# A change to a kernel

A Trainium2 kernel in raw Bass. Each change is traced through the code before it is run; then its result is given, and at the end why.

## The inputs

The reference program's inputs, by name, type and shape:

~~~text
x: float32 [4, 512, 512]
fside_BxS2xS2_0: float32 [4, 512, 512]
ctx_1024: float32 [4, 512, 256]
L0_ffn_gate_w: float32 [8, 512]
L0_ffn_w1: float32 [8, 512, 2048]
L0_ffn_b1: float32 [8, 2048]
L0_ffn_w2: float32 [8, 2048, 512]
L0_ffn_b2: float32 [8, 512]
~~~

## The kernel

This version passes the check below. Parts that the changes do not touch are left out, as marked.

~~~python
from contextlib import ExitStack
import concourse.bass as bass
from concourse import mybir
ALU = mybir.AluOpType
ACT = mybir.ActivationFunctionType
F32 = mybir.dt.float32
F32R = mybir.dt.float32r
BF16 = mybir.dt.bfloat16
U32 = mybir.dt.uint32
AX = mybir.AxisListType
ds = bass.ds
P = 128
# ... lines 13 to 28 left out
):
    B, T, D = x.shape
    O = gate_up.shape[1]
    I = ctx_w.shape[2]
    E, _, DFF = w1.shape
    TOPK = 2
    TT = T // P
    KD = D // P
    KI = I // P
# ... lines 38 to 53 stand in the diff
            return stack.enter_context(nc.sbuf_tensor(name, shape, dt))
        def sem(name):
            return ctx.enter_context(nc.semaphore(name))
        def each(name):
            return [sem(f"{name}{b}") for b in range(B)]
        slot = [ctx.enter_context(nc.psum_tensor(f"slot{i}", [P, 2, 512], F32)) for i in range(4)]
# ... lines 60 to 70 stand in the diff
        SLOTS = [uses.split() for uses in SLOT_USES]
        ALL_DRAINED = [len(uses) for uses in SLOTS]
        def place(use):
            for i, uses in enumerate(SLOTS):
# ... lines 75 to 82 stand in the diff
        neg_half = sb("neg_half", [P, 4])
        half = sb("half", [P, 4])
        euler = sb("euler", [P, TOPK * NT])
        gwt_hi = sb("gwt_hi", [P, KD, E], F32R)
        gwt_lo = sb("gwt_lo", [P, KD, E], F32R)
# ... lines 88 to 95 left out
        lk = sb("lk", [P, TOPK, NT])
        lmax = sb("lmax", [P, NT])
        lsub = sb("lsub", [P, TOPK, NT])
        lexp = sb("lexp", [P, TOPK, NT])
# ... lines 100 to 116 stand in the diff
        var_e = [batch_sb(f"var_e{c}_", [P, TT]) for c in (1, 2)]
        rstd = [batch_sb(f"rstd{c}_", [P, TT]) for c in (1, 2)]
        nmean = [batch_sb(f"nmean{c}_", [P, TT]) for c in (1, 2)]
        nmr = [batch_sb(f"nmr{c}_", [P, TT]) for c in (1, 2)]
        peak = [batch_sb("peak_x", [P, 2, KD]), batch_sb("peak_a", [P, 2, KI])]
        clip = batch_sb("clip", [P, 2, KD])
        crec = batch_sb("crec", [P, KD])
        ratio = batch_sb("ratio", [P, KD])
        sroot = batch_sb("sroot", [P, KD])
        smooth = batch_sb("smooth", [P, 2, KD])
# ... lines 127 to 149 stand in the diff
        filled = [sem(f"filled{i}") for i in range(4)]
        drained = [sem(f"drained{i}") for i in range(4)]
        dve_link = sem("dve_link")
        pool_link = sem("pool_link")
        gwt_ps, gwt_ready = sem("gwt_ps"), sem("gwt_ready")
        var_ready, rstd_ready, nmr_ready = each("var_ready"), each("rstd_ready"), each("nmr_ready")
        xn_ready, xn2_ready = each("xn_ready"), each("xn2_ready")
        ratio_ready, root_ready, smooth_ready = each("ratio_ready"), each("root_ready"), each("smooth_ready")
        srow_ready, wmul_ready = each("srow_ready"), each("wmul_ready")
# ... lines 159 to 178 stand in the diff
            sp.dma_start(gw_rows, gate_w).then_inc(gw_load, 16)
            def load_x(b):
                sp.dma_start(res[:, b * TT:(b + 1) * TT, :], x_v[b]).then_inc(x_load[b], 16)
            def load_w(b):
                sp.dma_start(wv[b][:, :, :], wt_v[b]).then_inc(w_load[b], 16)
# ... lines 184 to 191 left out
            for b in range(B):
                sp.dma_start(cv[b][:, :, :], cx_v[b]).then_inc(c_load[b], 16)
            sp.wait_ge(top_ready, 1)
# ... lines 195 to 228 stand in the diff
            for j in range(TT):
                sp.wait_ge(y_free, before + (B - 1) * TT + j + 1)
                sp.dma_start(out_v[B - 1, :, j, :], res[:, (B - 1) * TT + j, :]).then_inc(stored, 16)
            sp.wait_ge(stored, 16 * (B - 1 + TT))
        @block.gpsimd
        def _(pool):
            g = nc.gpsimd
            g.memset(ident[:, :], 0.0).then_inc(pool_link, 1)
# ... lines 237 to 321 left out
            add_residual(2, 1)
            add_residual(3, 0)
# ... lines 324 to 332 stand in the diff
            pe.wait_ge(consts_ready, 1)
            pe.wait_ge(gw_load, 16)
            for k in range(KD):
                last = t.transpose(bank[7][:, k * E:(k + 1) * E], gw_rows[:, k * P:(k + 1) * P], ident[0:E, 0:E])
            last.then_inc(gwt_ps, 1)
            pe.wait_ge(gwt_ready, 1)
            def fill(use):
                i, n = place(use)
                if n:
                    pe.wait_ge(drained[i], n)
                return slot[i], filled[i]
            def emptied(use):
                i, n = place(use)
                pe.wait_ge(drained[i], n + 1)
            def raw_weight(b, h):
                pe.wait_ge(w_load[b], 16)
                ps, full = fill(f"w.{b}.{h}")
                for k in range(H):
                    for j in range(OT):
                        at = (H * h + k) * P
                        last = t.transpose(ps[:, k, j * P:(j + 1) * P], wv[b][:, j, at:at + P], ident[:, :])
                last.then_inc(full, 1)
            def raw_context(b):
# ... lines 356 to 360 left out
                last.then_inc(full, 1)
# ... lines 362 to 387 left out
            def rounded_w(b, c, h):
# ... lines 389 to 395 left out
                last.then_inc(full, 1)
            def scale_row(b, c):
# ... lines 398 to 401 left out
                last.then_inc(full, 1)
            def product(b, c, h):
# ... lines 404 to 408 left out
                for j in range(H):
                    at = (H * h + j) * P
                    for k in range(n):
                        last = t.matmul(ps[:, j, :], xq[b][:, k, at:at + P], wq[b][:, k, :],
                                        start=(k == 0), stop=(k == n - 1))
                last.then_inc(full, 1)
            def gated(b):
                ps, full = fill(f"a.{b}")
                for j in range(TT):
                    pe.wait_ge(a_ready[b], j + 1)
                    for k in range(KI):
                        last = t.transpose(ps[:, k, j * P:(j + 1) * P], xv[b][:, j, k * P:(k + 1) * P], ident[:, :])
                last.then_inc(full, 1)
            def normed2(b, h):
                ps, full = fill(f"y.{b}.{h}")
                for j in range(TT):
                    pe.wait_ge(xn2_ready[b], j + 1)
                    for k in range(H):
                        at = (H * h + k) * P
# ... lines 428 to 442 stand in the diff
                ps, full = fill("e")
                t.matmul(ps[:, 0, 0:E], logit_sum[:, 0:1].to_broadcast([E, P]), ident[0:E, 0:E],
                         start=True, stop=True).then_inc(full, 1)
            def logit_columns():
                for i in range(4):
                    pe.wait_ge(drained[i], ALL_DRAINED[i])
                for n in range(NT):
                    last = t.transpose(bank[3][:, n * E:(n + 1) * E],
                                       wsc_row[n // TT][0:E, n % TT * P:(n % TT + 1) * P], ident[0:E, 0:E])
                last.then_inc(logcol_ps, 1)
# ... lines 453 to 541 left out
            normed2(3, 1)
            router(2)
# ... lines 544 to 595 stand in the diff
            def normalise(b, c):
                act.wait_ge(nmr_ready[b], c)
                for j in range(TT):
                    s.activation(xv[b][:, j, :], res[:, b * TT + j, :], ACT.Identity, bias=nmr[c - 1][b][:, j:j + 1],
                                 scale=rstd[c - 1][b][:, j:j + 1]).then_inc(xn_ready[b] if c == 1 else xn2_ready[b], 1)
            sums = [0]
            def summed(ins):
                sums[0] += 1
                ins.then_inc(mom_link, 1)
                act.wait_ge(mom_link, sums[0])
            def moments(b, c):
                act.wait_ge(x_load[b], 16)
                for j in range(TT):
                    ins = s.activation(xv[b][:, j, :], res[:, b * TT + j, :], ACT.Identity,
# ... lines 610 to 612 left out
                for j in range(TT):
                    ins = s.activation(xv[b][:, j, :], res[:, b * TT + j, :], ACT.Square,
                                       bias=nmean[0][b][:, j:j + 1], accum_out=mv[b][:, j, 1:2])
# ... lines 616 to 618 left out
            def drain(use):
                i, n = place(use)
                act.wait_ge(filled[i], n + 1)
                return slot[i], drained[i]
            def keep_smooth_row(b, c):
                n = D if c == 1 else I
                ps, _ = drain(f"r{c}.{b}")
                s.copy(rows[b][:, 0:n], ps[:, 1, 0:n]).then_inc(srow_ready[b], 1)
            def round_x(b, c):
                n = D if c == 1 else I
                act.wait_ge(xscale_ready[b], c)
                for j in range(TT):
                    v = xv[b][:, j, 0:n]
                    s.activation(v, v, ACT.Copy, bias=ROUND, scale=rscale[b][:, 0, j:j + 1]).then_inc(xr_ready[b], 1)
            def integers_x(b, c, h):
                act.wait_ge(wmul_ready[b], OT * c)
                ps, empty = drain(f"xq{c}.{b}.{h}" if c == 1 else f"xq2.{b}")
                s.activation(xq[b][:, H * h:H * h + H, :], ps[:, :, :], ACT.Copy, bias=-ROUND).then_inc(empty, 1)
            def integers_w(b, c, h):
                ps, empty = drain(f"wq{c}.{b}.{h}" if c == 1 else f"wq2.{b}")
                s.activation(wq[b][:, H * h:H * h + H, :], ps[:, :, :], ACT.Copy, bias=-ROUND).then_inc(empty, 1)
            def keep_scale_row(b, c):
                ps, empty = drain(f"s{c}.{b}")
                s.copy(wsc_row[b][:, :], ps[:, 0, :]).then_inc(empty, 1)
            def gate(b, h):
                i, n = place(f"p1.{b}.{h}")
# ... lines 645 to 662 stand in the diff
            moments(1, 1)
            normalise(0, 1)
# ... lines 665 to 713 left out
            integers_x(1, 2, 0)
            gate(3, 1)
# ... lines 716 to 723 stand in the diff
            keep_scale_row(2, 2)
            keep_logits(0)
            round_x(3, 2)
            keep_scale_row(3, 2)
# ... lines 728 to 772 stand in the diff
            chain = [0]
            def link(ins):
                chain[0] += 1
                ins.then_inc(dve_link, 1)
                dve.wait_ge(dve_link, chain[0])
# ... lines 778 to 780 left out
            v.tensor_tensor(gwt_lo[:, :, :], g_ps, gwt_hi[:, :, :].bitcast(F32), ALU.subtract).then_inc(gwt_ready, 1)
            def drain(use):
                i, n = place(use)
                dve.wait_ge(filled[i], n + 1)
                return slot[i], drained[i]
            def emptied(use):
                i, n = place(use)
                dve.wait_ge(drained[i], n + 1)
            def moments(b, c):
# ... lines 790 to 800 left out
                v.tensor_scalar(var_e[c - 1][b][:, :], mv[b][:, :, 1], LN_EPS, None, ALU.add).then_inc(var_ready[b], 1)
# ... lines 802 to 837 left out
            def smooth_x(b, c):
                n = D if c == 1 else I
                dve.wait_ge(srow_ready[b], c)
                ps, empty = drain(f"r{c}.{b}")
                row = ps[:, 0:1, 0:n].to_broadcast([P, TT, n])
                m = xv[b][:, :, 0:n]
                v.tensor_tensor(m, m, row, ALU.mult).then_inc(empty, 1)
# ... lines 845 to 849 left out
            def dequant(b, c, h):
                emptied(f"s{c}.{b}")
                ps, empty = drain(f"p{c}.{b}.{h}")
                dst = xv[b] if c == 1 else wv[b]
                for j in range(H):
                    ins = v.scalar_tensor_tensor(out=dst[:, H * h + j, :], in0=ps[:, j, :],
                                                 scalar=scale[b][:, 0, H * h + j:H * h + j + 1], in1=wsc_row[b][:, :],
# ... lines 857 to 867 stand in the diff
                v.tensor_reduce(logit_sum[:, :], logit_part[:, :], AX.X, ALU.add).then_inc(sum_ready, 1)
                ps, empty = drain("e")
                v.tensor_copy(sum_row[:, :], ps[:, 0, 0:E]).then_inc(empty, 1)
# ... lines 871 to 873 left out
            def pick_logits():
# ... lines 875 to 880 left out
                for k in range(TOPK):
                    link(v.tensor_tensor(picked[:, :, :], cols,
                                         onehot[:, k:k + 1, :].to_broadcast([P, NT, E]), ALU.mult))
                    link(v.tensor_reduce(lk[:, k, :], picked[:, :, :], AX.X, ALU.add))
# ... lines 885 to 897 stand in the diff
            amax_w(1, 0)
# ... lines 899 to 972 left out
            keep_lo(2, 1)
# ... lines 974 to 1030 stand in the diff
def kernel(**inputs):
    import numpy as np
# ... lines 1033 to 1036 left out
    for name in _INS:
        a = np.ascontiguousarray(inputs[name])
        arrays[f"in_{name}"] = a
        args.append(nc.dram_tensor(f"in_{name}", a.shape, mybir.dt.from_np(a.dtype), kind="ExternalInput").ap())
    args.append(nc.dram_tensor("out_x", _OUT, F32, kind="ExternalOutput").ap())
# ... lines 1042 to 1044 left out
~~~

## The check

Each version is built for the chip and then run in the instruction-level simulator with its race detector on. The run must end, and the outputs must be finite and agree with the reference within bounds. A version can fail by a data race, a semaphore race, a deadlock, NaN or inf, wrong values, a read of memory that it has not written, or a refusal by the build. The simulator fills memory that was never written with NaN and refuses most reads of bytes that still belong to an earlier tile. The race detector takes semaphore waits and drains, with what follows from them, as order. Queue order serves between TensorE's matmuls and transposes, except in the row-tile case below; on another engine it does not order a compute instruction's write after an earlier compute instruction's read, whatever the distance. It also counts as data races, when nothing orders them, two engines on one PSUM bank and 32-partition quadrant, reads included; two matmuls from different row tiles of one tiling mode into one bank and quadrant; and two Pool instructions in which different Q7 cores both read or both write the same 16 partitions, the cores being counted from each operand's start partition. A wait on an engine's compute instruction covers its earlier compute instructions. Most reads of SBUF or PSUM bytes last written under another tensor's name are refused, padding included.

## Change 1, to the kernel above

~~~diff
--- before.py
+++ after.py
@@ -38,16 +38,17 @@
     OT = O // P
     H = KD // 2
     NT = B * TT
-    FT = 4
-    GROUPS = DFF // (FT * P)
-    PAIRS = TOPK * GROUPS // 2
+    FW = 2 * P
+    EP = DFF // FW
+    PAIRS = TOPK * EP
+    NU = PAIRS * 2
     assert O == 2 * I and T == 512 and D == 512 and OT == TT == KD == 4
     x_v = x.rearrange("b (p j) d -> b p j d", j=TT)
     out_v = out.rearrange("b (p j) d -> b p j d", j=TT)
     wt_v = gate_up.rearrange("b (j p) d -> b p j d", p=P)
     cx_v = ctx_w.rearrange("b (j p) i -> b p j i", p=P)
-    w1_v = w1.rearrange("e (k p) (u f) -> e u p k f", p=P, f=P)
-    w2_v = w2.rearrange("e (u f) d -> e u f d", f=P)
+    w1_v = w1.rearrange("e (k p) (u f) -> e u p k f", p=P, f=FW)
+    w2_v = w2.rearrange("e (u r f) d -> e u f r d", r=2, f=P)
     b1_v = b1.rearrange("e (u f) -> e u f", f=P)
     with ExitStack() as ctx:
         def sb(name, shape, dt=F32, stack=ctx):
@@ -60,11 +61,11 @@
         bank = [slot[i // 2][:, i % 2, :] for i in range(8)]
         SLOT_USES = (
             ("w.3.0 c.1 x.2.1 p1.0.1 wq1.1.0 x.3.1 a.0 r1.3 p1.2.1 s1.3 wq1.3.0 xq1.3.1 p1.3.0 wq2.1 c.3 a.3 xq2.2 "
-             "r2.3 s2.3 wq2.3 p2.3.0 y.1.1 y.2.1 r.2 "),
+             "r2.3 s2.3 wq2.3 p2.3.0 y.1.1 y.2.1 r.2 e "),
             ("w.2.0 w.3.1 x.2.0 xq1.0.0 wq1.0.0 x.3.0 wq1.1.1 xq1.2.0 xq1.2.1 wq1.2.1 c.2 wq1.3.1 xq2.1 p2.1.0 "
-             "y.0.0 wq2.2 r.0 p2.2.1 p2.3.1 y.1.0 y.2.0 "),
+             "y.0.0 wq2.2 r.0 p2.2.1 p2.3.1 y.1.0 y.2.0 r.3 "),
             ("w.0.1 w.1.0 x.0.1 x.1.1 w.2.1 s1.0 r1.1 xq1.1.0 xq1.1.1 s1.1 p1.1.0 wq1.2.0 s1.2 p1.2.0 xq2.0 s2.0 "
-             "p2.0.0 a.2 s2.1 p2.1.1 xq2.3 r.1 y.3.1 r.3 e "),
+             "p2.0.0 a.2 s2.1 p2.1.1 xq2.3 r.1 y.3.1 "),
             ("w.0.0 w.1.1 x.0.0 x.1.0 r1.0 c.0 xq1.0.1 wq1.0.1 p1.0.0 r1.2 p1.1.1 r2.0 xq1.3.0 a.1 wq2.0 r2.1 "
              "p2.0.1 p1.3.1 r2.2 y.0.1 s2.2 p2.2.0 y.3.0 "),
         )
@@ -75,8 +76,11 @@
                 if use in uses:
                     return i, uses.index(use)
         res = sb("res", [P, NT, D])
-        xt_hi = sb("xt_hi", [P, KD, B * T], F32R)
-        xt_lo = sb("xt_lo", [P, KD, B * T], F32R)
+        N_OP = 14
+        B11H, B11L, B21H, B21L, B22H, B22L, T1H, T1L, T3H, T3L, T2H, T2L, T4L, T4H = range(N_OP)
+        HI_AT = ((B11H, B21H), (T1L, B22H))
+        LO_AT = ((B11L, B21L), (T3L, B22L))
+        FULL_AT = ((T2H, T4H), (T1H, T3H))
         ident = sb("ident", [P, P])
         ones = sb("ones", [P, P])
         iota8 = sb("iota8", [P, E])
@@ -100,17 +104,18 @@
         lden = sb("lden", [P, NT])
         lrec = sb("lrec", [P, NT])
         rw = sb("rw", [P, PAIRS, NT])
-        b1_rows = sb("b1_rows", [TOPK * GROUPS * FT, P])
+        b1_rows = sb("b1_rows", [NU, P])
         gelu_warm = sb("gelu_warm", [P, 1])
-        b1_col = sb("b1_col", [P, TOPK * GROUPS * FT])
+        b1_col = sb("b1_col", [P, NU])
+        b1_now = sb("b1_now", [P, 2])
         early = ExitStack()
         def batch_sb(name, shape, dt=F32):
             return [sb(f"{name}{b}", shape, dt, early) for b in range(B)]
+        xf = [sb(f"xf{tp}", [P, N_OP, H * T], F32, early) for tp in range(2)]
+        def part(tp, i, n=1):
+            return xf[tp][:, i:i + n, :].rearrange("p o t -> p (o t)")
         wv = batch_sb("wv", [P, OT, D])
         cv = batch_sb("cv", [P, OT, I])
-        xq = batch_sb("xq", [P, KD, T], BF16)
-        xv = batch_sb("xv", [P, TT, D])
-        wq = batch_sb("wq", [P, KD, O], BF16)
         wsc_row = batch_sb("wsc_row", [P, O])
         stats = batch_sb("stats", [P, TT, 6])
         mv = batch_sb("mv", [P, TT, 2])
@@ -127,23 +132,40 @@
         rmax = batch_sb("rmax", [P, 2, TT])
         scale = batch_sb("scale", [P, 2, TT])
         rscale = batch_sb("rscale", [P, 2, TT])
-        rows = [xq[b][:, :, :].bitcast(F32).rearrange("p k t -> p (k t)") for b in range(B)]
         gw_rows = wsc_row[0][0:E, :]
+        XV_AT = ((B11H, 2), (B21H, 2), (B22H, 2), (T2L, 2))
+        XQ_AT = (T2H, T1H, T3H, T2L)
+        WQ_AT = (T4H, T1L, T3L, T4L)
+        xv = [part(1, i, n).rearrange("p (j d) -> p j d", j=TT) for i, n in XV_AT]
+        rows = [part(0, i) for i in XQ_AT]
+        xq = [part(0, i).bitcast(BF16).rearrange("p (k t) -> p k t", k=KD) for i in XQ_AT]
+        wq = [part(0, i).bitcast(BF16).rearrange("p (k o) -> p k o", k=KD) for i in WQ_AT]
         early.close()
-        raw1 = sb("raw1", [P, FT, KD, P])
-        raw2 = sb("raw2", [P, FT, D])
-        w1_hi, w1_lo, w2_hi, w2_lo = [], [], [], []
-        def weight_set(h):
-            w1_hi.append(sb(f"w1_hi{h}", [P, FT, KD, P], F32R))
-            w1_lo.append(sb(f"w1_lo{h}", [P, FT, KD, P], F32R))
-            w2_hi.append(sb(f"w2_hi{h}", [P, FT, D], F32R))
-            w2_lo.append(sb(f"w2_lo{h}", [P, FT, D], F32R))
-        weight_set(0)
-        hid = [sb(f"hid{h}", [P, T]) for h in range(2)]
-        h_hi = [sb(f"h_hi{h}", [P, T], F32R) for h in range(2)]
-        h_lo = [sb(f"h_lo{h}", [P, T], F32R) for h in range(2)]
+        xo = [sb(f"xo{tp}", [P, N_OP, H, T], F32R) for tp in range(2)]
+        def whole(tp, i):
+            return xo[tp][:, i, :, :].rearrange("p k t -> p (k t)")
+        raw1 = sb("raw1", [P, KD, FW])
+        raw2 = sb("raw2", [P, 2, D])
+        ssum = sb("ssum", [P, 4, H, P])
+        a_hi = sb("a_hi", [P, 7, H, P], F32R)
+        a_lo = sb("a_lo", [P, 7, H, P], F32R)
+        w2_hi = sb("w2_hi", [P, 2, D], F32R)
+        w2_lo = sb("w2_lo", [P, 2, D], F32R)
         b2_row = sb("b2_row", [P, TOPK, D])
-        weight_set(1)
+        h_hi = sb("h_hi", [P, 4, T], F32R)
+        h_lo = sb("h_lo", [P, 4, T], F32R)
+        e1 = sb("e1", [P, T])
+        e2 = sb("e2", [P, T])
+        e3 = sb("e3", [P, T])
+        hid11 = sb("hid11", [P, T])
+        hid = (hid11, e3, e1, e2)
+        def block_a(f, h):
+            return raw1[:, H * h:H * h + H, f * P:f * P + P]
+        A11, A12, A21, A22 = block_a(0, 0), block_a(0, 1), block_a(1, 0), block_a(1, 1)
+        S1, S2, S3, S4 = (ssum[:, i, :, :] for i in range(4))
+        A_OF = (A11, S2, A12, S3, S1, A22, S4)
+        T_ORDER = (1, 3, 4, 5)
+        B_OF = ((B11H, B11L), (T2H, T2L), (B21H, B21L), (T3H, T3L), (T1H, T1L), (T4H, T4L), (B22H, B22L))
         consts_ready = sem("consts_ready")
         x_load, w_load, c_load, gw_load = each("x_load"), each("w_load"), each("c_load"), sem("gw_load")
         mom_link = sem("mom_link")
@@ -159,20 +181,24 @@
         xscale_ready, wscale_ready = each("xscale_ready"), each("wscale_ready")
         xr_ready, wr_ready = each("xr_ready"), each("wr_ready")
         silu_ready, a_ready, res_added = each("silu_ready"), each("a_ready"), each("res_added")
-        hi_ready = each("hi_ready")
+        lo_ready = each("lo_ready")
+        tsum_ready = [sem(f"tsum_ready{tp}") for tp in range(2)]
+        thi_ready = [sem(f"thi_ready{tp}") for tp in range(2)]
+        t_ready = [sem(f"t_ready{tp}") for tp in range(2)]
         sum_ready, top_ready = sem("sum_ready"), sem("top_ready")
         logcol_ps, lsub_ready, lexp_ready = sem("logcol_ps"), sem("lsub_ready"), sem("lexp_ready")
-        raw1_load = [sem(f"raw1_load{s}") for s in range(FT)]
-        raw2_load = [sem(f"raw2_load{s}") for s in range(FT)]
+        raw1_load, raw2_load = sem("raw1_load"), sem("raw2_load")
         b1_load, b2_load = sem("b1_load"), sem("b2_load")
         b1_ps, b1_ready = sem("b1_ps"), sem("b1_ready")
-        raw_in = sem("raw_in")
-        w_hi_ready, w_ready = sem("w_hi_ready"), sem("w_ready")
-        up_ready, hid_ready, h_ready = sem("up_ready"), sem("hid_ready"), sem("h_ready")
+        raw1_in, raw2_in = sem("raw1_in"), sem("raw2_in")
+        sums_ready, a_hi_ready, a_ops_ready = sem("sums_ready"), sem("a_hi_ready"), sem("a_ops_ready")
+        w2_hi_ready, w2_ready, w2_free = sem("w2_hi_ready"), sem("w2_ready"), sem("w2_free")
+        prod_done, e1_ready, comb_ready = sem("prod_done"), sem("e1_ready"), sem("comb_ready")
+        hid_ready, h_ready = sem("hid_ready"), sem("h_ready")
         y_ready, y_free = sem("y_ready"), sem("y_free")
         stored = sem("stored")
-        up_bank, y_bank = bank[0:2], bank[4:8]
-        STEPS = FT * B
+        x_bank, p_bank, w_bank, y_bank = bank[0], bank[1], bank[2], bank[4:8]
+        b1_bank = bank[7][:, 0:NU]
         block = ctx.enter_context(nc.Block())
         @block.sync
         def _(sp):
@@ -195,34 +221,30 @@
             def value_of(k):
                 return sp.value_load(top_i[0:1, k:k + 1], min_val=0, max_val=E - 1)
             expert = [value_of(0)]
-            def load_unit(e, u, s):
-                sp.dma_start(raw1[:, s, :, :], w1_v[ds(e, 1), ds(u, 1)].rearrange("e u p k f -> (e u p) k f")
-                             ).then_inc(raw1_load[s], 16)
-                sp.dma_start(raw2[:, s, :], w2_v[ds(e, 1), ds(u, 1)].rearrange("e u f d -> (e u f) d")
-                             ).then_inc(raw2_load[s], 16)
-            for s in range(FT):
-                load_unit(expert[0], s, s)
-                if s == 1:
-                    expert.append(value_of(1))
-                    for k in range(TOPK):
-                        sp.dma_start(b1_rows[k * GROUPS * FT:(k + 1) * GROUPS * FT, :],
-                                     b1_v[ds(expert[k], 1)].rearrange("e u f -> (e u) f")).then_inc(b1_load, 16)
+            def load_w1(p):
+                sp.dma_start(raw1[:, :, :], w1_v[ds(expert[p // EP], 1), p % EP].rearrange("e p k f -> (e p) k f")
+                             ).then_inc(raw1_load, 16)
+            def load_w2(p):
+                sp.dma_start(raw2[:, :, :], w2_v[ds(expert[p // EP], 1), p % EP].rearrange("e f r d -> (e f) r d")
+                             ).then_inc(raw2_load, 16)
+            load_w1(0)
+            load_w2(0)
+            expert.append(value_of(1))
+            for k in range(TOPK):
+                sp.dma_start(b1_rows[2 * k * EP:2 * (k + 1) * EP, :],
+                             b1_v[ds(expert[k], 1)].rearrange("e u f -> (e u) f")).then_inc(b1_load, 16)
             for k in range(TOPK):
                 sp.dma_start(b2_row[:, k, :], b2[ds(expert[k], 1), :].to_broadcast([P, D])).then_inc(b2_load, 16)
-            for s in range(FT):
-                sp.wait_ge(raw1_load[s], 16)
-                sp.sem_inc(raw_in, 1)
-                sp.wait_ge(raw2_load[s], 16)
-                sp.sem_inc(raw_in, 1)
-            for g in range(1, TOPK * GROUPS):
-                for s in range(FT):
-                    sp.wait_ge(w_ready, 2 * ((g - 1) * FT + s) + 2)
-                    load_unit(expert[g // GROUPS], (g % GROUPS) * FT + s, s)
-                    sp.wait_ge(raw1_load[s], 16 * (g + 1))
-                    sp.sem_inc(raw_in, 1)
-                    sp.wait_ge(raw2_load[s], 16 * (g + 1))
-                    sp.sem_inc(raw_in, 1)
-            before = TT + (TOPK * GROUPS - 1) * NT
+            for p in range(1, PAIRS):
+                sp.wait_ge(a_ops_ready, 7 * p)
+                load_w1(p)
+                sp.wait_ge(w2_ready, 2 * p)
+                load_w2(p)
+                sp.wait_ge(raw1_load, 16 * (p + 1))
+                sp.sem_inc(raw1_in, 1)
+                sp.wait_ge(raw2_load, 16 * (p + 1))
+                sp.sem_inc(raw2_in, 1)
+            before = TT + (PAIRS - 1) * NT
             for b in range(B - 1):
                 sp.wait_ge(y_free, before + (b + 1) * TT)
                 sp.dma_start(out_v[b], res[:, b * TT:(b + 1) * TT, :]).then_inc(stored, 16)
@@ -324,9 +346,74 @@
             add_residual(3, 1)
             inv_std(2, 2)
             inv_std(3, 2)
+            def kept(b, h):
+                slot_i, n = place(f"y.{b}.{h}")
+                pool.wait_ge(drained[slot_i], n + 1)
+            def operand_sums(tp, router_use):
+                even, odd = 2 * tp, 2 * tp + 1
+                slot_i, n = place(router_use)
+                kept(even, 0)
+                kept(odd, 0)
+                pool.wait_ge(filled[slot_i], n + 1)
+                g.tensor_tensor(part(tp, T1L), part(tp, T1H), part(tp, T2H), ALU.subtract).then_inc(tsum_ready[tp], 1)
+                kept(odd, 1)
+                pool.wait_ge(tsum_ready[tp], 1)
+                g.tensor_tensor(part(tp, T2L), part(tp, T3H), part(tp, T1L), ALU.subtract).then_inc(tsum_ready[tp], 1)
+                g.tensor_tensor(part(tp, T3L), part(tp, T3H), part(tp, T1H), ALU.subtract).then_inc(tsum_ready[tp], 1)
+                kept(even, 1)
+                pool.wait_ge(tsum_ready[tp], 2)
+                g.tensor_tensor(part(tp, T4L), part(tp, T4H), part(tp, T2L), ALU.subtract).then_inc(tsum_ready[tp], 1)
+            operand_sums(0, "r.1")
             pool.wait_ge(lsub_ready, TOPK)
             g.tensor_tensor(lexp[:, :, :].rearrange("p k n -> p (k n)"), euler[:, :],
                             lsub[:, :, :].rearrange("p k n -> p (k n)"), ALU.pow).then_inc(lexp_ready, 1)
+            def hid_lo(p, tp, i):
+                pool.wait_ge(hid_ready, 8 + 8 * (2 * p + tp) + 2 * i + 2)
+                g.tensor_tensor(h_lo[:, i, :], hid[i][:, :], h_hi[:, i, :].bitcast(F32), ALU.subtract
+                                ).then_inc(h_ready, 1)
+            def weight_sums(p):
+                pool.wait_ge(raw1_in, p + 1)
+                g.tensor_tensor(S1, A21, A22, ALU.add).then_inc(sums_ready, 1)
+                pool.wait_ge(sums_ready, 4 * p + 5)
+                g.tensor_tensor(S2, S1, A11, ALU.subtract).then_inc(sums_ready, 1)
+                g.tensor_tensor(S3, A11, A21, ALU.subtract).then_inc(sums_ready, 1)
+                pool.wait_ge(sums_ready, 4 * p + 6)
+                g.tensor_tensor(S4, A12, S2, ALU.subtract).then_inc(sums_ready, 1)
+            def weight_lo(p, i):
+                pool.wait_ge(a_hi_ready, 7 * p + 7 + i + 1)
+                g.tensor_tensor(a_lo[:, i, :, :], A_OF[i], a_hi[:, i, :, :].bitcast(F32), ALU.subtract
+                                ).then_inc(a_ops_ready, 1)
+            def down_lo(p, n, f):
+                pool.wait_ge(w2_hi_ready, 2 * p + 2 + n + 1)
+                g.tensor_tensor(w2_lo[:, f, :], raw2[:, f, :], w2_hi[:, f, :].bitcast(F32), ALU.subtract
+                                ).then_inc(w2_ready, 1)
+            def pair(p, first, final):
+                for i in range(4):
+                    hid_lo(p, 0, i)
+                if first:
+                    operand_sums(1, "r.3")
+                if not final:
+                    weight_sums(p)
+                    weight_lo(p, 0)
+                hid_lo(p, 1, 0)
+                if not final:
+                    weight_lo(p, 1)
+                    weight_lo(p, 2)
+                hid_lo(p, 1, 1)
+                if not final:
+                    weight_lo(p, 3)
+                hid_lo(p, 1, 2)
+                hid_lo(p, 1, 3)
+                if not final:
+                    weight_lo(p, 4)
+                    weight_lo(p, 5)
+                    weight_lo(p, 6)
+                    down_lo(p, 0, 1)
+                    down_lo(p, 1, 0)
+            pair(0, True, False)
+            with pool.Fori(1, PAIRS - 1) as p:
+                pair(p, False, False)
+            pair(PAIRS - 1, False, True)
         @block.tensor
         def _(pe):
             t = nc.tensor
@@ -428,15 +515,16 @@
                         last = t.transpose(ps[:, k, j * P:(j + 1) * P], xv[b][:, j, at:at + P], ident[:, :])
                 last.then_inc(full, 1)
             def router(b):
-                emptied(f"y.{b}.0")
-                emptied(f"y.{b}.1")
                 ps, full = fill(f"r.{b}")
-                at, n = b * T, 0
-                for k in range(KD):
-                    for a, v in ((gwt_hi, xt_hi), (gwt_hi, xt_lo), (gwt_lo, xt_hi)):
-                        last = t.matmul(ps[0:E, 0, :], a[:, k, :], v[:, k, at:at + T],
-                                        start=(n == 0), stop=(n == 3 * KD - 1))
-                        n += 1
+                n = 0
+                for h in range(KD // H):
+                    pe.wait_ge(lo_ready[b], h + 1)
+                    hi, lo = HI_AT[b % 2][h], LO_AT[b % 2][h]
+                    for k in range(H):
+                        for a, v in ((gwt_hi, hi), (gwt_hi, lo), (gwt_lo, hi)):
+                            last = t.matmul(ps[0:E, 0, :], a[:, H * h + k, :], xo[b // 2][:, v, k, :],
+                                            start=(n == 0), stop=(n == 3 * KD - 1))
+                            n += 1
                 last.then_inc(full, 1)
             def expert_sums():
                 pe.wait_ge(sum_ready, 1)
@@ -544,52 +632,67 @@
             router(3)
             expert_sums()
             logit_columns()
-            def up(group, h, f, at):
-                pe.wait_ge(w_ready, 2 * (group * FT + f) + 1)
+            def strassen(p, tp, i, dst, start, first):
+                if tp == 0:
+                    pe.wait_ge(a_ops_ready, 7 * p + i + 1)
+                if first and i in T_ORDER:
+                    pe.wait_ge(t_ready[tp], T_ORDER.index(i) + 1)
+                hi, lo = B_OF[i]
                 n = 0
-                for k in range(KD):
-                    for a, v in ((w1_hi, xt_hi), (w1_hi, xt_lo), (w1_lo, xt_hi)):
-                        last = t.matmul(up_bank[f % 2][:, :], a[h][:, f, k, :], v[:, k, ds(at, T)],
-                                        start=(n == 0), stop=(n == 3 * KD - 1))
+                for k in range(H):
+                    for a, v in ((a_hi, hi), (a_hi, lo), (a_lo, hi)):
+                        last = t.matmul(dst, a[:, i, k, :], xo[tp][:, v, k, :], start=(start and n == 0),
+                                        stop=(n == 3 * H - 1), skip_group_check=True)
                         n += 1
-                last.then_inc(up_ready, 1)
-            def down(group, h, f, b):
-                pe.wait_ge(w_ready, 2 * (group * FT + f) + 2)
-                pe.wait_ge(h_ready, group * STEPS + b * FT + f + 1)
+                last.then_inc(prod_done, 1)
+            def down(p, tp, s, i, f, start):
+                q = 2 * p + tp
+                pe.wait_ge(h_ready, 4 + 4 * q + i + 1)
                 for j in range(TT):
-                    if f == 0:
-                        pe.wait_ge(y_free, group * NT + b * TT + j + 1)
+                    if start:
+                        pe.wait_ge(y_free, 8 * q + TT * s + j + 1)
                     n = 0
                     for a, v in ((h_hi, w2_hi), (h_hi, w2_lo), (h_lo, w2_hi)):
-                        last = t.matmul(y_bank[j][:, :], a[f % 2][:, j * P:(j + 1) * P], v[h][:, f, :],
-                                        start=(f == 0 and n == 0), stop=(f == FT - 1 and n == 2),
+                        last = t.matmul(y_bank[j][:, :], a[:, i, j * P:(j + 1) * P], v[:, f, :],
+                                        start=(start and n == 0), stop=(not start and n == 2),
                                         skip_group_check=True)
                         n += 1
-                    if f == FT - 1:
+                    if not start:
                         last.then_inc(y_ready, 1)
-            def pair_of_groups(p, final):
-                for h in range(2):
-                    group = 2 * p + h
-                    with pe.Fori(0, B - 1) as b:
-                        for f in range(FT):
-                            if f < FT - 1:
-                                up(group, h, f + 1, b * T)
-                            else:
-                                up(group, h, 0, b * T + T)
-                            down(group, h, f, b)
-                    for f in range(FT):
-                        if f < FT - 1:
-                            up(group, h, f + 1, (B - 1) * T)
-                        elif not (final and h):
-                            up(group + 1, 1 - h, 0, 0)
-                        down(group, h, f, B - 1)
-            up(0, 0, 0, 0)
+                return last
+            def pair(p, first, final):
+                for tp in range(2):
+                    q = 2 * p + tp
+                    pe.wait_ge(hid_ready, 8 * q + 2)
+                    strassen(p, tp, 0, x_bank, True, first)
+                    pe.wait_ge(comb_ready, 5 * q + 4)
+                    strassen(p, tp, 1, p_bank, True, first)
+                    pe.wait_ge(e1_ready, q + 1)
+                    strassen(p, tp, 2, x_bank, False, first)
+                    pe.wait_ge(comb_ready, 5 + 5 * q + 1)
+                    strassen(p, tp, 3, p_bank, False, first)
+                    pe.wait_ge(comb_ready, 5 * q + 5)
+                    strassen(p, tp, 4, w_bank, True, first)
+                    pe.wait_ge(comb_ready, 5 + 5 * q + 2)
+                    strassen(p, tp, 5, p_bank, False, first)
+                    pe.wait_ge(comb_ready, 5 + 5 * q + 3)
+                    strassen(p, tp, 6, w_bank, False, first)
+                    if first and tp == 0:
+                        pe.wait_ge(b1_ready, 1)
+                    if tp == 0:
+                        pe.wait_ge(w2_ready, 2 * p + 2)
+                    down(p, tp, 0, 0, 0, True)
+                    down(p, tp, 0, 2, 1, False)
+                    last = down(p, tp, 1, 1, 1, True)
+                    if tp == 1 and not final:
+                        last.then_inc(w2_free, 1)
+                    down(p, tp, 1, 3, 0, False)
             pe.wait_ge(b1_load, 16 * TOPK)
-            t.transpose(bank[2][:, 0:TOPK * GROUPS * FT], b1_rows[:, :],
-                        ident[0:TOPK * GROUPS * FT, 0:TOPK * GROUPS * FT]).then_inc(b1_ps, 1)
-            with pe.Fori(0, PAIRS - 1) as p:
-                pair_of_groups(p, False)
-            pair_of_groups(PAIRS - 1, True)
+            t.transpose(b1_bank, b1_rows[:, :], ident[0:NU, 0:NU]).then_inc(b1_ps, 1)
+            pair(0, True, False)
+            with pe.Fori(1, PAIRS - 1) as p:
+                pair(p, False, False)
+            pair(PAIRS - 1, False, True)
         @block.scalar
         def _(act):
             s = nc.scalar
@@ -645,18 +748,27 @@
                 act.wait_ge(drained[i], n + 1)
                 for j in range(H * h, H * h + H):
                     s.activation(xv[b][:, j, 0:I], xv[b][:, j, 0:I], ACT.Silu).then_inc(silu_ready[b], 1)
-            def keep_hi(b, h):
-                ps, _ = drain(f"y.{b}.{h}")
-                s.copy(xt_hi[:, H * h:H * h + H, b * T:b * T + T], ps[:, :, :]).then_inc(hi_ready[b], 1)
+            def keep_block(b, h):
+                ps, empty = drain(f"y.{b}.{h}")
+                s.copy(xo[b // 2][:, HI_AT[b % 2][h], :, :], ps[:, :, :])
+                s.copy(part(b // 2, FULL_AT[b % 2][h]), ps[:, :, :].rearrange("p k t -> p (k t)")).then_inc(empty, 1)
+            def operand_hi(tp, at, sums):
+                hi, lo = at
+                act.wait_ge(tsum_ready[tp], sums)
+                s.copy(whole(tp, hi), part(tp, lo)).then_inc(thi_ready[tp], 1)
+            def operands_hi(tp):
+                operand_hi(tp, (T2H, T2L), 2)
+                operand_hi(tp, (T3H, T3L), 3)
+                operand_hi(tp, (T1H, T1L), 3)
+                operand_hi(tp, (T4H, T4L), 4)
             def keep_logits(b):
                 ps, empty = drain(f"r.{b}")
                 s.activation(wsc_row[b][0:E, :], ps[0:E, 0, :], ACT.Copy, accum_out=logit_part[:, b:b + 1]
                              ).then_inc(empty, 1)
-            def split_hi(f):
-                act.wait_ge(raw1_load[f], 16)
-                s.copy(w1_hi[0][:, f], raw1[:, f]).then_inc(w_hi_ready, 1)
-                act.wait_ge(raw2_load[f], 16)
-                s.copy(w2_hi[0][:, f], raw2[:, f]).then_inc(w_hi_ready, 1)
+            def weight_hi(i):
+                s.copy(a_hi[:, i, :, :], A_OF[i]).then_inc(a_hi_ready, 1)
+            def down_hi(f):
+                s.copy(w2_hi[:, f, :], raw2[:, f, :]).then_inc(w2_hi_ready, 1)
             act.wait_ge(consts_ready, 1)
             s.preload_act_table(ACT.Silu)
             moments(0, 1)
@@ -716,8 +828,8 @@
             keep_smooth_row(2, 2)
             normalise(0, 2)
             round_x(2, 2)
-            keep_hi(0, 0)
-            keep_hi(0, 1)
+            keep_block(0, 0)
+            keep_block(0, 1)
             integers_x(2, 2, 0)
             integers_w(2, 2, 0)
             keep_smooth_row(3, 2)
@@ -728,45 +840,85 @@
             integers_x(3, 2, 0)
             integers_w(3, 2, 0)
             normalise(1, 2)
-            keep_hi(1, 0)
-            keep_hi(1, 1)
+            keep_block(1, 0)
+            keep_block(1, 1)
             normalise(2, 2)
             normalise(3, 2)
-            keep_hi(2, 0)
-            keep_hi(2, 1)
+            keep_block(2, 0)
+            keep_block(2, 1)
             keep_logits(1)
-            keep_hi(3, 0)
-            keep_hi(3, 1)
+            keep_block(3, 0)
+            keep_block(3, 1)
+            operand_hi(0, (T2H, T2L), 2)
             keep_logits(2)
+            operand_hi(0, (T3H, T3L), 3)
+            operand_hi(0, (T1H, T1L), 3)
+            operand_hi(0, (T4H, T4L), 4)
             keep_logits(3)
-            split_hi(0)
-            for f in range(1, FT):
-                split_hi(f)
             s.activation(gelu_warm[:, :], half[:, 0:1], ACT.Gelu_apprx_tanh)
+            act.wait_ge(raw1_load, 16)
+            weight_hi(0)
+            act.wait_ge(sums_ready, 2)
+            weight_hi(1)
+            weight_hi(2)
+            act.wait_ge(sums_ready, 4)
+            weight_hi(3)
+            weight_hi(4)
+            weight_hi(5)
+            weight_hi(6)
+            act.wait_ge(raw2_load, 16)
+            down_hi(1)
+            down_hi(0)
             act.wait_ge(b1_ps, 1)
-            s.copy(b1_col[:, :], bank[2][:, 0:TOPK * GROUPS * FT]).then_inc(b1_ready, 1)
+            s.copy(b1_col[:, :], b1_bank).then_inc(b1_ready, 1)
             act.wait_ge(b1_ready, 1)
-            def pair_of_groups(p, final):
-                for h in range(2):
-                    group = 2 * p + h
-                    with act.Fori(0, B) as b:
-                        for f in range(FT):
-                            act.wait_ge(up_ready, group * STEPS + b * FT + f + 1)
-                            col = group * FT + f
-                            bias = b1_col[:, ds(col, 1)]
-                            s.activation(hid[f % 2][:, :], up_bank[f % 2][:, :], ACT.Gelu_apprx_tanh,
-                                         bias=bias).then_inc(hid_ready, 1)
-                            s.activation(h_hi[f % 2][:, :], up_bank[f % 2][:, :], ACT.Gelu_apprx_tanh,
-                                         bias=bias).then_inc(hid_ready, 1)
-                            nxt = 1 - h
-                            if f == 2 and not (final and h):
-                                n = (group + 1) * FT + b
-                                act.wait_ge(raw_in, 2 * n + 2)
-                                s.copy(w1_hi[nxt][:, ds(b, 1)], raw1[:, ds(b, 1)]).then_inc(w_hi_ready, 1)
-                                s.copy(w2_hi[nxt][:, ds(b, 1)], raw2[:, ds(b, 1)]).then_inc(w_hi_ready, 1)
-            with act.Fori(0, PAIRS - 1) as p:
-                pair_of_groups(p, False)
-            pair_of_groups(PAIRS - 1, True)
+            def gelu(p, i, f, src):
+                bias = b1_now[:, f:f + 1]
+                s.activation(h_hi[:, i, :], src, ACT.Gelu_apprx_tanh, bias=bias).then_inc(hid_ready, 1)
+                s.activation(hid[i][:, :], src, ACT.Gelu_apprx_tanh, bias=bias).then_inc(hid_ready, 1)
+            def pair(p, first, final):
+                for tp in range(2):
+                    q = 2 * p + tp
+                    refill = tp == 1 and not final
+                    def next_hi(i):
+                        if refill:
+                            act.wait_ge(prod_done, 14 * p + 7 + i + 1)
+                            weight_hi(i)
+                    act.wait_ge(prod_done, 7 * q + 1)
+                    act.wait_ge(h_ready, 4 + 4 * q)
+                    s.copy(e1[:, :], x_bank).then_inc(e1_ready, 1)
+                    if tp == 0:
+                        s.copy(b1_now[:, :], b1_col[:, ds(2 * p, 2)]).then_inc(b1_ready, 1)
+                        act.wait_ge(b1_ready, p + 2)
+                    if refill:
+                        act.wait_ge(sums_ready, 4 * p + 8)
+                    next_hi(0)
+                    act.wait_ge(prod_done, 7 * q + 3)
+                    gelu(p, 0, 0, x_bank)
+                    next_hi(1)
+                    next_hi(2)
+                    act.wait_ge(comb_ready, 5 + 5 * q + 3)
+                    gelu(p, 1, 1, e3[:, :])
+                    next_hi(3)
+                    act.wait_ge(comb_ready, 5 + 5 * q + 4)
+                    gelu(p, 2, 1, e1[:, :])
+                    act.wait_ge(comb_ready, 5 + 5 * q + 5)
+                    gelu(p, 3, 0, e2[:, :])
+                    for i in (4, 5, 6):
+                        next_hi(i)
+                    if first and tp == 0:
+                        operands_hi(1)
+                    if refill:
+                        act.wait_ge(raw2_in, p + 1)
+                        act.wait_ge(w2_free, p + 1)
+                        down_hi(1)
+                        act.wait_ge(y_ready, 16 * p + 16)
+                        down_hi(0)
+            act.sem_inc(hid_ready, 8)
+            pair(0, True, False)
+            with act.Fori(1, PAIRS - 1) as p:
+                pair(p, False, False)
+            pair(PAIRS - 1, False, True)
         @block.vector
         def _(dve):
             v = nc.vector
@@ -857,11 +1009,16 @@
                                                  op0=ALU.mult, op1=ALU.mult)
                 ins.then_inc(empty, 1)
             def keep_lo(b, h):
-                ps, empty = drain(f"y.{b}.{h}")
-                dve.wait_ge(hi_ready[b], h + 1)
-                v.tensor_tensor(xt_lo[:, H * h:H * h + H, b * T:b * T + T], ps[:, :, :],
-                                xt_hi[:, H * h:H * h + H, b * T:b * T + T].bitcast(F32), ALU.subtract
-                                ).then_inc(empty, 1)
+                emptied(f"y.{b}.{h}")
+                tp, p = b // 2, b % 2
+                v.tensor_tensor(whole(tp, LO_AT[p][h]), part(tp, FULL_AT[p][h]),
+                                whole(tp, HI_AT[p][h]).bitcast(F32), ALU.subtract).then_inc(lo_ready[b], 1)
+            def operands_lo(tp):
+                dve.wait_ge(tsum_ready[tp], 4)
+                for n, (hi, lo) in enumerate(((T2H, T2L), (T3H, T3L), (T1H, T1L), (T4H, T4L))):
+                    dve.wait_ge(thi_ready[tp], n + 1)
+                    v.tensor_tensor(whole(tp, lo), part(tp, lo), whole(tp, hi).bitcast(F32), ALU.subtract
+                                    ).then_inc(t_ready[tp], 1)
             def choose_experts():
                 for b in range(B):
                     emptied(f"r.{b}")
@@ -885,13 +1042,27 @@
                 link(v.tensor_tensor(lmax[:, :], lk[:, 0, :], lk[:, 1, :], ALU.max))
                 for k in range(TOPK):
                     v.tensor_tensor(lsub[:, k, :], lk[:, k, :], lmax[:, :], ALU.subtract).then_inc(lsub_ready, 1)
-            def split_lo(f):
-                dve.wait_ge(w_hi_ready, 2 * f + 1)
-                v.tensor_tensor(w1_lo[0][:, f], raw1[:, f], w1_hi[0][:, f].bitcast(F32), ALU.subtract
-                                ).then_inc(w_ready, 1)
-                dve.wait_ge(w_hi_ready, 2 * f + 2)
-                v.tensor_tensor(w2_lo[0][:, f], raw2[:, f], w2_hi[0][:, f].bitcast(F32), ALU.subtract
-                                ).then_inc(w_ready, 1)
+            def weight_lo(i):
+                dve.wait_ge(a_hi_ready, i + 1)
+                v.tensor_tensor(a_lo[:, i, :, :], A_OF[i], a_hi[:, i, :, :].bitcast(F32), ALU.subtract
+                                ).then_inc(a_ops_ready, 1)
+            def weight_sum(n, dst, a, b, op):
+                v.tensor_tensor(dst, a, b, op).then_inc(sums_ready, 1)
+                dve.wait_ge(sums_ready, n)
+            def first_weights():
+                dve.wait_ge(raw1_load, 16)
+                weight_sum(1, S1, A21, A22, ALU.add)
+                weight_sum(2, S2, S1, A11, ALU.subtract)
+                weight_lo(0)
+                weight_sum(3, S3, A11, A21, ALU.subtract)
+                weight_sum(4, S4, A12, S2, ALU.subtract)
+                for i in range(1, 7):
+                    weight_lo(i)
+                dve.wait_ge(raw2_load, 16)
+                for n, f in enumerate((1, 0)):
+                    dve.wait_ge(w2_hi_ready, n + 1)
+                    v.tensor_tensor(w2_lo[:, f, :], raw2[:, f, :], w2_hi[:, f, :].bitcast(F32), ALU.subtract
+                                    ).then_inc(w2_ready, 1)
             dve.sem_inc(y_free, TT)
             amax_w(0, 0)
             amax_w(0, 1)
@@ -974,57 +1145,58 @@
             keep_lo(3, 0)
             keep_lo(3, 1)
             choose_experts()
+            operands_lo(0)
             pick_logits()
-            split_lo(0)
-            for f in range(1, FT):
-                split_lo(f)
+            first_weights()
             dve.wait_ge(lexp_ready, 1)
             link(v.tensor_tensor(lden[:, :], lexp[:, 0, :], lexp[:, 1, :], ALU.add))
             link(v.reciprocal(lrec[:, :], lden[:, :]))
             for p in range(PAIRS):
-                ins = v.tensor_tensor(rw[:, p, :], lexp[:, p * TOPK // PAIRS, :], lrec[:, :], ALU.mult)
+                ins = v.tensor_tensor(rw[:, p, :], lexp[:, p // EP, :], lrec[:, :], ALU.mult)
             link(ins)
-            def pair_of_groups(p, final):
-                for h in range(2):
-                    group = 2 * p + h
-                    last_group = final and h == 1
-                    with dve.Fori(0, B) as b:
-                        for f in range(FT):
-                            step = group * STEPS + b * FT + f
-                            dve.wait_ge(hid_ready, 2 * step + 2)
-                            v.tensor_tensor(h_lo[f % 2][:, :], hid[f % 2][:, :], h_hi[f % 2][:, :].bitcast(F32),
-                                            ALU.subtract).then_inc(h_ready, 1)
-                            nxt = 1 - h
-                            if f == 2 and not last_group:
-                                n = (group + 1) * FT + b
-                                dve.wait_ge(w_hi_ready, 2 * n + 2)
-                                v.tensor_tensor(w1_lo[nxt][:, ds(b, 1)], raw1[:, ds(b, 1)],
-                                                w1_hi[nxt][:, ds(b, 1)].bitcast(F32), ALU.subtract
-                                                ).then_inc(w_ready, 1)
-                                v.tensor_tensor(w2_lo[nxt][:, ds(b, 1)], raw2[:, ds(b, 1)],
-                                                w2_hi[nxt][:, ds(b, 1)].bitcast(F32), ALU.subtract
-                                                ).then_inc(w_ready, 1)
-                            if last_group and f < TOPK:
-                                for j in range(TT):
-                                    k = f
-                                    r = res[:, ds(b * TT + j, 1), :].rearrange("p o d -> p (o d)")
-                                    ins = v.scalar_tensor_tensor(
-                                        out=r, in0=b2_row[:, k, :], scalar=rw[:, k * (PAIRS // TOPK), ds(b * TT + j, 1)],
-                                        in1=r, op0=ALU.mult, op1=ALU.add)
-                                ins.then_inc(dve_link, 1)
-                                dve.wait_ge(dve_link, chain[0] + TOPK * b + f + 1)
+            dve.sem_inc(comb_ready, 5)
+            dve.sem_inc(h_ready, 4)
+            def pair(p, first, final):
+                for tp in range(2):
+                    q = 2 * p + tp
+                    def combine(dst, src, other):
+                        v.tensor_tensor(dst[:, :], src, other[:, :], ALU.add).then_inc(comb_ready, 1)
+                    dve.wait_ge(prod_done, 7 * q + 2)
+                    dve.wait_ge(e1_ready, q + 1)
+                    dve.wait_ge(h_ready, 4 + 4 * q)
+                    combine(e2, p_bank, e1)
+                    dve.wait_ge(prod_done, 7 * q + 4)
+                    combine(e3, p_bank, e1)
+                    dve.wait_ge(prod_done, 7 * q + 5)
+                    dve.wait_ge(comb_ready, 5 + 5 * q + 2)
+                    combine(e3, w_bank, e3)
+                    dve.wait_ge(prod_done, 7 * q + 6)
+                    combine(e1, p_bank, e1)
+                    dve.wait_ge(prod_done, 7 * q + 7)
+                    combine(e2, w_bank, e2)
+                    if tp == 1:
+                        dve.wait_ge(y_free, TT + NT * p + 2 * TT)
+                        for k in range(TOPK):
+                            r = res[:, ds(p, 1), :].rearrange("p o d -> p (o d)")
+                            weight = rw[:, k * EP, ds(p, 1)]
+                            v.scalar_tensor_tensor(out=r, in0=b2_row[:, k, :], scalar=weight, in1=r,
+                                                   op0=ALU.mult, op1=ALU.add).then_inc(dve_link, 1)
+                            dve.wait_ge(dve_link, chain[0] + TOPK * p + k + 1)
+                    for s in range(2):
                         for j in range(TT):
-                            dve.wait_ge(y_ready, group * NT + b * TT + j + 1)
-                            r = res[:, ds(b * TT + j, 1), :].rearrange("p o d -> p (o d)")
-                            ins = v.scalar_tensor_tensor(
-                                out=r, in0=y_bank[j][:, :], scalar=rw[:, p, ds(b * TT + j, 1)] if final else
-                                rw[:, ds(p, 1), ds(b * TT + j, 1)].rearrange("p a b -> p (a b)"),
-                                in1=r, op0=ALU.mult, op1=ALU.add)
-                            ins.then_inc(y_free, 1)
+                            n = (2 * tp + s) * TT + j
+                            dve.wait_ge(y_ready, NT * p + n + 1)
+                            r = res[:, n, :]
+                            v.scalar_tensor_tensor(out=r, in0=y_bank[j][:, :],
+                                                   scalar=rw[:, ds(p, 1), n:n + 1].rearrange("p a b -> p (a b)"),
+                                                   in1=r, op0=ALU.mult, op1=ALU.add).then_inc(y_free, 1)
+                    if first and tp == 0:
+                        operands_lo(1)
             dve.wait_ge(b2_load, 16 * TOPK)
-            with dve.Fori(0, PAIRS - 1) as p:
-                pair_of_groups(p, False)
-            pair_of_groups(PAIRS - 1, True)
+            pair(0, True, False)
+            with dve.Fori(1, PAIRS - 1) as p:
+                pair(p, False, False)
+            pair(PAIRS - 1, False, True)
 LINKS = 44
 _INS = ["x", "fside_BxS2xS2_0", "ctx_1024", "L0_ffn_gate_w", "L0_ffn_w1", "L0_ffn_b1", "L0_ffn_w2", "L0_ffn_b2"]
 _OUT = (4, 512, 512)
~~~

### Trace

1. The diff, hunk by hunk.
   - Constants: `FW`, `EP`, `PAIRS`, `NU`; the `w1_v`/`w2_v` views.
   - `SLOT_USES`: `r.3` moves to slot 1 and `e` to slot 0.
   - SBUF: `xt_hi`/`xt_lo` give way to `xf` and `xo`, two names over the same bytes. `xv`, `xq`, `wq` and `rows` become parts of `xf`. New tensors are `ssum`, `a_hi`, `a_lo`, `e1`..`e3`, `hid11`, `b1_now`.
   - Semaphores: `lo_ready`, `tsum_ready`, `thi_ready`, `t_ready`, `prod_done`, `e1_ready`, `comb_ready` and others.
   - Banks: 0 to 2 for products, 4 to 7 for the down result, 7 first for `b1`.
   - SP: one weight unit per pair.
   - Pool: operand sums, weight sums and all low parts in the loop.
   - PE: `router`, `strassen`, `down`.
   - ACT: `keep_block`, `operand_hi`, `gelu`.
   - DVE: `keep_lo`, `operands_lo`, `combine`, `res` updates.

2. Do the seven products give the right hidden blocks? `x_bank` = A11·B11 + A12·B21. `e2 = p_bank + e1` is P1+S2T2. `p_bank` then adds S3T3, so `e3` = P1+S2T2+S3T3, and `w_bank` adds S1T1, giving C22. `p_bank` adds A22·(B21−T2), so `e1` becomes C21. `w_bank` adds S4·B22, so `e2` becomes C12. The `down` calls pair i=0/f=0, i=2/f=1, i=1/f=1 and i=3/f=0, matching the bias index in `gelu`. The algebra holds.

3. Can `start=False` meet clear bits? Each bank opens with `start=True` at product 0, 1 or 4. The next group in that bank only accumulates, and no other matmul clears banks 0 to 2 in between. The Trainium skill's PSUM page says a matmul without the first flag adds where the bit is set, so the sums stand.

4. Are the product banks reused safely? For q=0 the initial 8 on `hid_ready` meets 2, and the initial 5 on `comb_ready` meets 4 and 5. For q=1, product 0 waits for 10, the first two gelus of q=0, which read `x_bank`. Product 1 waits for `comb_ready` 9, the fourth combine, and product 4 waits for 10, the fifth. Within q, products 3, 5 and 6 wait for combines 1, 2 and 3. For the last q the formulas only shift. All product-bank reads are covered.

5. Do `xf` and `xo` collide by name? Even blocks are kept in B11H/B21H under `xo` and whole in T2H/T4H under `xf`. Odd blocks go to T1L/B22H and T1H/T3H. `keep_lo` reads each under its writer's name. `operand_sums` rewrites T1L and T3L as `xf` after `filled` for `r.1` or `r.3`, hence after the routers read them as `xo`. `operand_hi` waits for sums 2, 3, 3, 4, covering Pool's reads of the full blocks. DVE's `keep_lo` reads are also behind it, since the router waited for `lo_ready`. `operands_lo` waits for sum 4 and for `thi_ready` 1 to 4 in the same T2, T3, T1, T4 order. No foreign-name read appears.

6. Early parts: `xq[3]` and `wq[3]` lie in T2L and T4L of tp 0. Pool's writes there follow draining of `y.1.0` and `y.1.1`, which PE filled after both `p2.3` products drained. `xv[0]` and `xv[1]` lie under B11H and B21H of tp 1, rewritten only on `y.2.0` and `y.2.1`. These close.

7. Weight refill: `load_w1(1)` waits for `a_ops_ready` 7 and `load_w2(1)` for `w2_ready` 2, so all readers of the raw bytes are done. Refill of `a_hi[i]` waits for `prod_done` 14p+7+i+1, the last product using it. `w2_hi[1]` waits for `w2_free` and `w2_hi[0]` for 16 more `y_ready`. This closes.

8. `y_free`: q=0, s=1, j=0 waits for 5, the four initial counts plus the first drain. q=1, s=0, j=0 waits for 9, the first drain of s=1. The bias update of `res[p]` waits for `y_free` 4+16p+8 and then for `dve_link`; `chain[0]` is fixed by then. That `PAIRS` equals 16 rests on DFF, which is 2048 by the shape of `L0_ffn_w1`.

9. Now the in-place buffers. `hid = (hid11, e3, e1, e2)`, with calls `gelu(p, 1, 1, e3[:, :])`, `gelu(p, 2, 1, e1[:, :])` and `gelu(p, 3, 0, e2[:, :])`. Each expands to `s.activation(h_hi[:, i, :], src, ...)` and then `s.activation(hid[i][:, :], src, ...)`. For i=1 the first instruction reads `e3`; the second reads `e3` and writes all of it. Does anything order that write after the first instruction's read? Between them there is only `.then_inc(hid_ready, 1)` on the first, and ACT has no wait on `hid_ready`. The waits on `comb_ready` 5+5q+3 to 5+5q+5 stand before the first activation and concern DVE's writes. The check states that on an engine other than TensorE queue order does not order a write after an earlier read, whatever the distance. The pair is therefore unordered.

10. Could it be one harmless overlap? The in-place read of the second instruction is its own. The conflict is with the separate first instruction, over the same 128 partitions and 2048 bytes. For i=0 the source is `x_bank` and the target `hid11`, so no conflict exists there. At q=0 the first pair met is i=1, then i=2 on `e1` and i=3 on `e2`, repeated every q.

11. Are the other ACT rewrites covered? `e1` is rewritten by `s.copy(e1[:, :], x_bank)` after `h_ready` 4+4q, and Pool reached that count only after every `hid_ready` of q−1. `b1_now` sits behind the same wait. DVE's rewrite of `e1` in the fourth combine follows its wait for `comb_ready` 5+5q+2. Only the pair inside `gelu` lacks such a chain.

12. Deadlock ahead of it: DVE's `operands_lo(0)` needs Pool's four sums and ACT's four copies, and neither waits on `pick_logits`. PE's `b1` transpose needs only SP loads. `strassen(0, 0, 0)` needs `a_ops_ready` 1 from `first_weights`. Execution therefore reaches `gelu` at q=0.

13. Weighing: values, bank reuse, names and counts close on the printed lines. The unordered write to `e3` after the previous ACT read is present on every schedule and is met in the first pair. The forecast is a data race reported in SBUF between the two activations of `gelu`.

Verdict before the run: it fails with a data race (chance of passing: 15 in 100).

### Result

The version passed the check.

## Why change 1 passed

A near version failed with a data race:

~~~text
PsumBankConflict: PSUM bank conflict (core 0): PE WRITE(slot1) and the earlier DVE READ(slot1) both use PSUM bank 3, partitions 0-31, and nothing orders them: the earlier instruction is DVE instruction #214 and engine PE is only synchronized with DVE instructions through #206.
Prior Instruction I-3565 : DVE TensorTensor wait:S[logcol_ps]>=1 out=[dt.float32@picked_set:[[128, 128], [1, 128]]] in=[dt.float32@slot1_set+512:[[1024, 128], [1, 128]], dt.float32@onehot_set:[[16, 128], [0, 16], [1, 8]]] op=AluOpType.mult  update:S[dve_link]++1
[cut]
~~~

From that version to this one:

~~~diff
--- before.py
+++ after.py
@@ -199,5 +199,5 @@
         stored = sem("stored")
         x_bank, p_bank, w_bank, y_bank = bank[0], bank[1], bank[2], bank[4:8]
-        b1_bank = bank[3][:, 2 * P:2 * P + NU]
+        b1_bank = bank[7][:, 0:NU]
         block = ctx.enter_context(nc.Block())
         @block.sync
@@ -678,4 +678,6 @@
                     pe.wait_ge(comb_ready, 5 + 5 * q + 3)
                     strassen(p, tp, 6, w_bank, False, first)
+                    if first and tp == 0:
+                        pe.wait_ge(b1_ready, 1)
                     if tp == 0:
                         pe.wait_ge(w2_ready, 2 * p + 2)
@@ -1189,4 +1191,6 @@
                                                    scalar=rw[:, ds(p, 1), n:n + 1].rearrange("p a b -> p (a b)"),
                                                    in1=r, op0=ALU.mult, op1=ALU.add).then_inc(y_free, 1)
+                    if first and tp == 0:
+                        operands_lo(1)
             dve.wait_ge(b2_load, 16 * TOPK)
             pair(0, True, False)
~~~

The change moves the `b1` transpose out of `bank[2]`, and the target is easy to get wrong. In the near version it was `bank[3][:, 2 * P:2 * P + NU]`. `logit_columns` also puts its transposes in bank 3, and `pick_logits` reads them. The message names that pair: PE's write to slot1 against DVE instruction #214, whose input is `slot1_set+512` and whose output is `picked`; PE was synchronized with DVE only through #206. Disjoint columns do not help: the check, like the Trainium skill's PSUM page, keeps two engines apart by bank and quadrant.

Here `b1_bank = bank[7][:, 0:NU]`. Slot 3's last use is `y.3.0`, and `logit_columns` waits `drained[i], ALL_DRAINED[i]` on all four slots before PE reaches this transpose. Bank 7 is also `y_bank[3]`, so ACT's `s.copy(b1_col[:, :], b1_bank)` must end before `down` writes there. `pe.wait_ge(b1_ready, 1)` ensures that: the copy is the first increment of `b1_ready`. The last lines of the repair, `operands_lo(1)`, have no part in this message: they supply the `t_ready[1]` counts, without which PE's first `tp == 1` products would wait for ever.

The in-place `gelu` pair raised no report. No printed wait separates the two activations. The second also reads the bytes that it overwrites, element for element, which is likely why the detector accepts it; the run does not show the reason.

On a chip. No chip run of this version is shown, and a pass in the simulator leaves that open.

The trace in hindsight. Step 9 made the fault of `s.activation(hid[i][:, :], src, ...)` following a read of the same `src`. It applied the stated write-after-read rule without asking how the detector treats a second instruction that itself reads those bytes before writing them. The run contradicts the forecast of a report, not that the pair is unordered; read literally, the stated rule would have supported that forecast, so printed code alone warns only that this is an exact in-place, elementwise update. Step 10 set that in-place read aside in one sentence, and step 13 then claimed a race on every schedule.

The place left unvisited is `b1_bank`. Step 1 lists bank 7, but step 12 says only that the `b1` transpose "needs only SP loads". Neither `ALL_DRAINED` nor `pe.wait_ge(b1_ready, 1)` was checked, though both are printed and bear on the bank's safety; the `h_ready` wait in `down`, through Pool's wait on `hid_ready`, also places ACT's copy before the write. The remaining counts, such as `y_free` 5 and 9 and `comb_ready` 9 and 10, recount correctly.

To carry over. When a small PE output moves to another PSUM bank, list every engine's last read of that whole bank before it and the next TensorE write after it, and find the wait for each. Do not rate an elementwise in-place update after another read of exactly the same bytes, the same `src`, on the same engine as a certain race report.
